# A change to a kernel

A Trainium2 kernel in raw Bass. Each change is traced through the code before it is run; then its result is given, and at the end why.

## The inputs

From the reference program:

~~~python
kernel_name = 'mk_conv_preact_d2_conv_nchw256_718ce3'
~~~

The reference program's inputs, by name, type and shape:

~~~text
x: float32 [4, 256, 64, 64]
L0_conv_w_off: float32 [27, 256, 3, 3]
L0_conv_b_off: float32 [27]
L0_conv_w_conv: float32 [256, 256, 3, 3]
L1_conv_w1: float32 [256, 256, 3, 3]
L1_conv_gamma1: float32 [256]
L1_conv_beta1: float32 [256]
L1_conv_w2: float32 [256, 256, 3, 3]
L1_conv_gamma2: float32 [256]
L1_conv_beta2: float32 [256]
~~~

## The kernel

This version passes the check below. Parts that the changes do not touch are left out, as marked.

~~~python
def build(nc, x, w_off, b_off, w_conv, w1, w2, bn_params, ident, group_avg, sel_hl, base, out):
    import concourse.bass as bass
    from concourse import mybir
    from contextlib import ExitStack
    F32, F32R, I32 = mybir.dt.float32, mybir.dt.float32r, mybir.dt.int32
    ALU, ACT, AX = mybir.AluOpType, mybir.ActivationFunctionType, mybir.AxisListType
    ds = bass.ds
    NB, C, H, W = 4, 256, 64, 64
    CT = C // 128
    TAPS = 9
    RC = 8
    PX = RC * W
    NR = H // RC
    NCH = NB * NR
    PT = PX // 128
# ... lines 16 to 20 left out
    tbl = [nc.dram_tensor(f"pixel_pairs{b}", (PAIR_ROWS, XP, 2, C), F32).ap() for b in range(NB)]
# ... lines 22 to 32 left out
    def need(eng, s, v):
        if not isinstance(v, int) or v > 0:
            eng.wait_ge(s, v)
# ... lines 36 to 41 left out
    def sb(stack, n, shape, dt=F32):
        return stack.enter_context(nc.sbuf_tensor(n, shape, dt))
    def ps(stack, n, shape, dt=F32):
        return stack.enter_context(nc.psum_tensor(n, shape, dt))
    with outer, names:
        qw = sb(outer, "qw", [128, CT, TAPS, C], F32R)
        bn1_stats = sb(outer, "bn1_stats", [128, CT, NCH, 6])
        po = sb(outer, "po", [128, 2, 2, CT, 10, W + 2], F32R)
        po_flat = po[:].rearrange("p q s t h w -> p (q s t h w)")
# ... lines 51 to 53 left out
        class Chunk:
            def __init__(self, b, r, r_half, p, first, last):
                self.b, self.r, self.p, self.first, self.last = b, r, p, first, last
                self.n, self.half = b * NR + r, b * (NR // 2) + r_half
                self.top = 1 if first else 0
                self.rows = 10 - (1 if first else 0) - (1 if last else 0)
                self.y0 = r * RC - (0 if first else 1)
# ... lines 61 to 73 left out
            for r in range(NR - peeled, NR):
                emit(r, r // 2, r % 2, False, r == NR - 1)
        one = ExitStack()
        with one:
# ... lines 78 to 89 stand in the diff
            posi = sb(one, "posi", [128, PT * 18], I32)
            mk = sb(one, "mk", [128, 2, PT * TAPS])
            quad = sb(one, "quad", [128, NR, NG], I32)
            wts = sb(one, "wts", [128, NR, 3 * NG])
            quad_c = sb(one, "quad_c", [128, 2, NG], I32)
            wts_c = sb(one, "wts_c", [128, 2, 3 * NG])
            xx = sb(one, "xx", [128, 4, CT, PX])
            xres, xz = xx[:, 0], xx[:, 3]
            V = xx[:, 1:3].rearrange("p t c x -> p t (c x)").rearrange("p t (j i w) -> p t j i w", j=4, w=W)
            x1c = sb(one, "x1c", [128, CT, PX])
# ... lines 100 to 106 stand in the diff
            st1 = sb(one, "st1", [128, CT, NR, 6])
            mv = sb(one, "mv", [128, CT, 2])
            gm = sb(one, "gm", [128, CT, 2])
            gsq = sb(one, "gsq", [128, CT])
# ... lines 111 to 117 left out
            pause = sb(one, "pause", [128, 2 * TAPS])
            scj = sb(one, "scj", [128, CT])
            bij = sb(one, "bij", [128, CT])
            psA = ps(one, "psA", [128, 512])
            psX = ps(one, "psX", [128, 512])
            psT = ps(one, "psT", [128, CT, PX])
            psD = ps(one, "psD", [128, CT, PX])
            psF = ps(one, "psF", [128, CT, PX])
            ps_yT, ps_om = psX[:, 0:C], psX[:, 256:256 + PT * 27]
            ps_gn0 = psX[:, 384:384 + 2 * CT]
            ps_gn1 = psX[:, 392:392 + 2 * CT]
# ... lines 129 to 134 stand in the diff
            w1_part = [xx[:, 1 + i].rearrange("p t x -> p (t x)")[:, 0:3 * C] for i in range(2)]
            pj = pl[:].rearrange("p q t r w -> p (q t r w)")[:, 0:2 * CT * 10 * (W + 2)].rearrange("p (q t h w) -> p q t h w", q=2, t=CT, h=10)
# ... lines 137 to 143 stand in the diff
            jt_posi = h1_flat[:, 936:936 + PT * 18].bitcast(I32)
            stage2 = G[:, 0:5, :].rearrange("p s c -> p (s c)")[:, 0:NW]
            above2 = G[:, 5:10, :].rearrange("p s c -> p (s c)")[:, 0:NW]
            raw_off = x1c[:].rearrange("p t x -> p (t x)")[:, 0:CT * TAPS * 27].rearrange(
                "p (t k j) -> p t k j", t=CT, k=TAPS)
# ... lines 149 to 159 left out
            s_gnst, s_gnmm, s_gnv, s_gnsq, s_gnok = sem("gn_moments"), sem("gn_group_sums"), sem("gn_var"), sem("gn_sqrt"), sem("gn_ready")
# ... lines 161 to 170 left out
            j_omc, j_om, j_sig, j_ix, j_idx = sem("j_om_evacuated"), sem("j_om_turned"), sem("j_om_ready"), sem("j_index_step"), sem("j_index_ready")
            o_load = [sem(f"o_x_loaded{i}") for i in range(2)]
            o_y, o_hi, o_split, o_conv = sem("o_y_ready"), sem("o_hi_ready"), sem("o_split_ready"), sem("o_conv_done")
            o_tr, o_yt, o_tw = sem("o_y_transposed"), sem("o_yT_ready"), sem("o_table_written")
            o_omc, o_om, o_sig, o_ix, o_idx = sem("o_om_evacuated"), sem("o_om_turned"), sem("o_om_ready"), sem("o_index_step"), sem("o_index_ready")
# ... lines 176 to 190 left out
            def schedule(eng, emit):
                for s in range(0, NB + 1):
                    def at(r, rh, p, first, last):
                        now = [Chunk(b, r, rh, p, first, last) if 0 <= b < NB else None for b in (s + 2, s + 1, s, s - 1)]
                        if last:
# ... lines 196 to 199 left out
                        f, before = now[3], None
                        if f and first and s > 1:
                            before = Chunk(s - 2, NR - 1, NR // 2 - 1, 1, False, True)
                        elif f and not first and s < NB:
# ... lines 204 to 211 stand in the diff
                return pl_b if s == NB and f.p else pl
            def acc_of(s, oc):
                return psD if s == NB and oc else psF
            def f_planes_step(f):
# ... lines 216 to 229 left out
            def _(sp):
                for dst, src in ((idn[:], ident), (gavg[:], group_avg)):
                    sp.dma_start(dst, src).then_inc(s_small, 16)
                for r in range(NR):
                    sp.dma_start(x_all[:, :, r * PX:(r + 1) * PX], rows_of(x, 0, r * RC, RC)).then_inc(h_load[r], 16)
                for dst, src in ((raw_off, w_off.rearrange("(t c) k j -> c t k j", c=128)), (selhl[:], sel_hl),
                                 (base_s[:].rearrange("p r i -> p (r i)"), base.rearrange("p r i -> p (r i)")), (gb[:], bn_params)):
                    sp.dma_start(dst, src).then_inc(s_const, 16)
                sp.wait_ge(s_zero, 2)
                sp.dma_start(boff[0:27, :], b_off.rearrange("(a o) -> a o", o=1)).then_inc(s_const, 16)
# ... lines 240 to 245 left out
                def load_z(z):
                    hold(sp, z_stat, z.n + CREDIT)
                    sp.dma_start(xz, rows_of(x, z.b, z.r * RC, RC)).then_inc(z_load[z.p], 16)
                def load_hz(r):
                    if r >= 4:
                        sp.wait_ge(z_stat, NR + CREDIT + r - 3)
                    sp.dma_start(xx[:, r % 4], rows_of(x, 1, r * RC, RC)).then_inc(hz_load[r % 4], 16)
# ... lines 253 to 261 left out
                def store_x1(b, r, n):
                    hold(sp, d_x1, n + 1 + CREDIT)
                    sp.dma_start(rows_of(x1_d, b, r * RC, RC), x1c[:]).then_inc(d_store, 16)
# ... lines 265 to 281 left out
                def write_table(b, r, src, done):
                    for h in range(2):
                        for up in range(2):
                            dst = tbl[b][ds(r * RC + h + 1 - up, PT, step=2), 1:1 + W, up, :]
                            sp.dma_start(dst.rearrange("t x c -> x t c"), src[64 * h:64 * h + 64, :, :]).then_inc(done, 16)
# ... lines 287 to 305 left out
                def emit(s, z, o, d, f, o2, f2, j, j2, fp, jp):
                    if z:
                        load_z(z)
                    if d:
                        hold(sp, d_x1, d.n + CREDIT)
                        sp.dma_start(xres, rows_of(x, d.b, d.r * RC, RC)).then_inc(d_xl[d.p], 16)
# ... lines 312 to 343 left out
                    for c in (fp, f if s == NB else None):
                        if c:
                            hold(sp, f_h, CT * (c.n + 1) + CREDIT)
                            sp.dma_start(rows_of(h1_d, c.b, c.r * RC, RC), h1c[:]).then_inc(f_store, 16)
# ... lines 348 to 359 left out
            def _(pool):
                pool.memset(ones[:], 1.0).then_inc(s_zero, 1)
                pool.memset(boff[:], 0.0).then_inc(s_zero, 1)
                pool.memset(xf[:], 0.0).then_inc(s_zero, 1)
                pool.memset(po[:].bitcast(F32), 0.0).then_inc(s_zero, 1)
                pool.memset(pl[:].bitcast(F32), 0.0).then_inc(s_zero, 1)
                pool.memset(eps_t[:], EPS).then_inc(s_zero, 1)
                def w2_ternary():
# ... lines 368 to 370 left out
                    pool.tensor_scalar(stage2, stage2, wall[:, 3:4], wall[:, 5:6], ALU.subtract, ALU.is_lt).then_inc(s_w2, 1)
                    pool.wait_ge(s_w2, 1)
                    pool.tensor_tensor(above2, above2, stage2, ALU.subtract).then_inc(s_w2, 1)
# ... lines 374 to 378 left out
                    pool.tensor_tensor(minus, both, g[1], ALU.subtract)
# ... lines 380 to 383 left out
                def emit(s, z, o, d, f, o2, f2, j, j2, fp, jp):
# ... lines 385 to 398 left out
                    hold(pool, d_tr, TAPS * (d.n - 1) + CREDIT)
                    pool.tensor_copy(quad_c[:, d.p, :], quad[:, ds(d.r, 1), :].rearrange("p r i -> p (r i)")).then_inc(d_qpick, 1)
                    hold(pool, d_qpick, d.n + 1)
                    for i in range(NG):
                        if i % PT == RING % PT:
                            hold(pool, d_tr, TAPS * d.n + (i - RING) // PT + 1 + CREDIT)
# ... lines 405 to 407 left out
                schedule(pool, emit)
            @block.scalar
            def _(act):
                act.wait_ge(s_zero, 6)
# ... lines 412 to 423 stand in the diff
                    act.activation(jt_om.rearrange("p t j -> p (t j)"), ps_jom, ACT.Copy).then_inc(j_sig, 1)
                    act.activation(jt_mk[:, 0, :].rearrange("p (t k) -> p t k", t=PT),
                                   ps_jom.rearrange("p (t j) -> p t j", t=PT)[:, :, 18:27], ACT.Sigmoid).then_inc(j_sig, 1)
                def jt_normalise(j):
                    act.wait_ge(j_load[j.p], 16 * j.half)
                    for t in range(CT):
                        v = xf[:, j.p, t, j.top:j.top + j.rows, :]
                        i = act.activation(v, v, ACT.Identity, bias=bij[:, t:t + 1], scale=scj[:, t:t + 1])
                    i.then_inc(j_y, 1)
                def head():
                    group_sqrt((0, 0))
                    act.wait_ge(s_gnok, 1)
                    def y_rows(r):
                        for t in range(CT):
                            v = x_all[:, t, r * PX:(r + 1) * PX]
                            i = act.activation(v, v, ACT.Identity, bias=bij[:, t:t + 1], scale=scj[:, t:t + 1])
                        i.then_inc(h_y, 1)
                    def turned(r):
                        for u in range(2):
# ... lines 443 to 445 left out
                            act.activation(yt_ring[r % 4][:, 2 * u:2 * u + 2, :].rearrange("p t c -> p (t c)"), psT[:, u, :], ACT.Copy).then_inc(h_yt, 1)
# ... lines 447 to 459 left out
                def om_turned(o):
                    act.wait_ge(o_om, o.n + 1)
                    need(act, o_idx, o.n)
                    act.activation(om[:].rearrange("p t j -> p (t j)"), ps_om, ACT.Copy).then_inc(o_sig, 1)
# ... lines 464 to 473 left out
                def emit(s, z, o, d, f, o2, f2, j, j2, fp, jp):
                    for k in range(TAPS):
                        if d and k > 0:
                            st_evac(d, k - 1)
                        if d:
                            if k == 0:
                                act.wait_ge(d_pick, d.n + 1)
                            for t in range(PT):
# ... lines 482 to 484 left out
                                act.activation(g, g, ACT.Copy, scale=wts_c[:, d.p, i:i + 1]).then_inc(d_scaled, 1)
# ... lines 486 to 489 left out
                        if o and 1 <= k < 1 + PT:
# ... lines 491 to 493 left out
                            act.activation(pixel_major(d, o)[:, k - 1, :], ps_yT, ACT.Copy).then_inc(o_yt, 1)
# ... lines 495 to 537 left out
                def st_evac(d, k):
                    need(act, d_tr, TAPS * d.n + k + 1 + CREDIT)
                    need(act, d_conv, TAPS * d.n + k - 2)
                    act.activation(ST[:, k % 3], psT[:], ACT.Copy).then_inc(d_st, 1)
                def planes_hi(s, f):
                    act.wait_ge(f_v, f.n + 1 + CREDIT)
                    act.wait_ge(f_conv, 4 * (f.n if s < NB or f.first else f.n - 1) + FC)
                    for t in range(CT):
                        i = act.activation(planes_of(s, f)[:, 0, t, :, 1:W + 1], V[:, t].rearrange("p j i w -> p (j i) w"), ACT.Copy)
                    i.then_inc(f_hi, 1)
                def h1_begin(s, f, oc):
                    act.wait_ge(f_conv, 4 * f.n + 2 * oc + 1 + FC)
                    act.wait_ge(f_store, 16 * f.n + CREDIT)
                    need(act, f_stat, CT * f.n)
                    act.activation(h1c[:, oc].rearrange("p (i y w) -> p y i w", y=2, w=W)[:, 0],
                                   acc_of(s, oc)[:, 0, 0:256].rearrange("p (i w) -> p i w", w=W), ACT.Copy).then_inc(f_begin, 1)
                def split_hi(o):
# ... lines 555 to 557 left out
                    for t in range(CT):
                        i = act.activation(po[:, o.p, 0, t, rows, 1:W + 1], xo[:, o.p, t, rows, :], ACT.Copy)
# ... lines 560 to 563 left out
                act.sem_inc(o_yt, PT * NR)
                act.sem_inc(o_omc, NR)
# ... lines 566 to 569 left out
            def _(dve):
                count = [0]
                def step(ins):
                    ins.then_inc(s_init, 1)
                    count[0] += 1
                    dve.wait_ge(s_init, count[0])
                for free in (f_v, f_h, o_split, d_x1, d_mac, z_stat):
                    dve.sem_inc(free, CREDIT)
                for done in (o_split, o_idx, z_stat):
                    dve.sem_inc(done, NR)
                dve.sem_inc(o_ix, IXS * NR)
# ... lines 581 to 589 stand in the diff
                    dve.tensor_reduce(wst[:, 1, part:part + 1], raw, AX.X, ALU.max)
                    return dve.tensor_reduce(wst[:, 2, part:part + 1], raw, AX.X, ALU.min)
                def weight_sums_ready(parts):
                    for m, op in enumerate((ALU.add, ALU.max, ALU.min)):
                        ins = dve.tensor_reduce(wst[:, m, 6:7], wst[:, m, 0:parts], AX.X, op)
                    step(ins)
                    dve.tensor_scalar(wst[:, 2, 6:7], wst[:, 2, 6:7], -1.0, None, ALU.mult).then_inc(s_wtr, 1)
                def weight_extremes(m):
                    dve.wait_ge(s_wrd, 2 * m + 1)
                    step(dve.tensor_reduce(wmm[:, 0:1], ps_w_row[m], AX.X, ALU.max))
                    dve.tensor_scalar(wmm[:, 1:3], idn[0:2, 0:2], wmm[:, 0:1], None, ALU.mult).then_inc(s_wtr, 1)
                def weight_limits(m):
                    dve.wait_ge(s_wrd, 2 * m + 2)
                    step(dve.tensor_copy(wall[:, 0:3], ps_w[m]))
                    step(dve.tensor_scalar(wall[:, 3:4], wall[:, 0:1], 1.0 / (C * C * TAPS), None, ALU.mult))
                    step(dve.tensor_tensor(wall[:, 1:2], wall[:, 1:2], wall[:, 3:4], ALU.subtract))
                    step(dve.scalar_tensor_tensor(wall[:, 2:3], wall[:, 2:3], -1.0, wall[:, 3:4], ALU.mult, ALU.subtract))
                    step(dve.tensor_tensor(wall[:, 4:5], wall[:, 1:2], wall[:, 2:3], ALU.subtract))
                    step(dve.tensor_scalar(wall[:, 4:5], wall[:, 4:5], 1.0 / 3.0, None, ALU.mult))
                    step(dve.tensor_tensor(wall[:, 5:6], wall[:, 2:3], wall[:, 4:5], ALU.add))
                    step(dve.tensor_tensor(wall[:, 6:7], wall[:, 1:2], wall[:, 4:5], ALU.subtract))
                def compare_w1(part):
                    t, y = part // 3, part % 3
                    raw, q = w1_part[part % 2], qw[:, t, 3 * y:3 * y + 3, :].rearrange("p k o -> p (k o)")
                    dve.tensor_scalar(q, raw, wall[:, 3:4], wall[:, 6:7], ALU.subtract, ALU.is_gt)
                    step(dve.tensor_scalar(raw, raw, wall[:, 3:4], wall[:, 5:6], ALU.subtract, ALU.is_lt))
                    dve.tensor_tensor(q, q.bitcast(F32), raw, ALU.subtract).then_inc(s_w1p, 1)
                def winograd_w1():
                    for t in range(CT):
# ... lines 619 to 621 left out
                        step(dve.tensor_scalar(mid, q[1].bitcast(F32), 0.5, None, ALU.mult))
                        dve.scalar_tensor_tensor(wino[:, t].rearrange("p k o -> p (k o)"), both, 0.5, mid, ALU.mult, ALU.subtract)
                        step(dve.scalar_tensor_tensor(q[1], both, 0.5, mid, ALU.mult, ALU.add))
                    dve.sem_inc(s_tern, 1)
                GS = 5
                def norm_moments(norm, stats):
                    c = NORMS.index(norm)
                    for t in range(CT):
                        ins = dve.bn_aggr(mv[:, t, :], stats[:, t].rearrange("p r s -> p (r s)"))
                    ins.then_inc(s_gsum, 1)
# ... lines 632 to 636 left out
                def norm_variance(norm):
# ... lines 638 to 643 left out
                    dve.tensor_tensor(gsq[:], gm[:, :, 1], gsq[:], ALU.subtract).then_inc(s_gch, 1)
                    dve.wait_ge(s_gch, GS * c + 4)
                    dve.tensor_scalar(gsq[:], gsq[:], 0.0, None, ALU.max).then_inc(s_gnv, 1)
                def norm_scale(norm, scale, bias):
                    c = NORMS.index(norm)
                    dve.wait_ge(s_gnsq, c + 1)
                    dve.reciprocal(scale, gsq[:]).then_inc(s_gch, 1)
                    dve.wait_ge(s_gch, GS * c + 5)
                    dve.scalar_tensor_tensor(bias, gm[:, :, 0], -1.0, scale, ALU.mult, ALU.mult).then_inc(s_gnok, 1)
# ... lines 653 to 682 left out
                def h1_rows(s, f, oc):
                    dve.wait_ge(f_begin, CT * f.n + oc + 1)
                    dve.wait_ge(f_conv, 4 * f.n + 2 * oc + 2 + FC)
                    acc = acc_of(s, oc)
# ... lines 687 to 691 left out
                    dve.wait_ge(f_part, CT * f.n + oc + 1)
                    dve.tensor_tensor(both, both, acc[:, :, 256:512].rearrange("p b (i w) -> p b i w", w=W), ALU.add).then_inc(f_h, 1)
                    dve.wait_ge(f_h, CT * f.n + oc + 1 + CREDIT)
                    dve.bn_stats(bn1_stats[:, oc, ds(f.n, 1), :].rearrange("p r s -> p (r s)"), h1c[:, oc, :]).then_inc(f_stat, 1)
                def finish_deform(b, r, n, p, half):
                    dve.wait_ge(d_conv, TAPS * (n + 1))
# ... lines 698 to 709 left out
                def indices(o, part, om, pos, posi, mk, sig, ix, idx):
                    c0 = [IXS * o.n + (IX0 if part else 0)]
                    def go(ins):
                        ins.then_inc(ix, 1)
# ... lines 714 to 737 left out
                    for q in range(2):
                        ins = dve.tensor_tensor(kt(w3[:, 1 + q, :]), yx(P, 1 - q), yx(Lf, 1 - q), ALU.mult)
# ... lines 740 to 767 left out
                def head():
# ... lines 769 to 777 left out
                    j0, j1 = Chunk(0, 0, 0, 0, True, False), Chunk(0, 1, 0, 1, False, False)
# ... lines 779 to 801 left out
                def emit(s, z, o, d, f, o2, f2, j, j2, fp, jp):
# ... lines 803 to 809 left out
                    for k in range(TAPS):
# ... lines 811 to 850 left out
                        if s == NB - 1 and k in (1, 3, 5) and (d.is_row(4) or d.is_row(5)):
                            part = k // 2 + (3 if d.is_row(5) else 0)
                            dve.wait_ge(s_w2l, 48 if d.is_row(4) else 96)
                            weight_sums(part, w2_part[k // 2]).then_inc(s_w2p, 1)
# ... lines 855 to 869 left out
                        if s == 0 and k == 3:
                            for r, p0, loaded in ((0, 0, 32), (3, 2, 64), (4, 4, 96)):
                                if d.is_row(r):
                                    dve.wait_ge(s_w1, loaded)
                                    for part in (p0, p0 + 1):
                                        weight_sums(part, w1_part[part % 2]).then_inc(s_w1p, 1)
# ... lines 876 to 902 left out
            def _(pe):
# ... lines 904 to 908 left out
                    pe.wait_ge(s_wtr, 2 * m + 2)
                    pe.matmul(ps_w[m][:, 0:1], ones[:], wst[:, 0, 6:7], start=True, stop=True)
                    pe.matmul(ps_w[m][:, 1:3], ones[0:2, :], wmm[:, 1:3], start=True, stop=True).then_inc(s_wrd, 1)
                def group_sums(norm):
# ... lines 913 to 926 stand in the diff
                    if bank == 0:
                        if oc == 0:
                            if s == 1 and f.first:
                                pe.wait_ge(s_tern, 1)
                            pe.wait_ge(f_split, f.n + 1)
                        pe.wait_ge(f_h, CT * f.n + CREDIT + (oc if s < NB else 0 if oc or f.first else -1))
                    for half, j in enumerate(((1, 0), (2, 3))[bank]):
                        for dx in range(3):
                            for t in range(CT):
                                w = wino[:, t, dx] if j == 2 else qw[:, t, (0, 3, None, 6)[j] + dx]
                                for part in range(2):
                                    ins = pe.matmul(acc[:, bank, half * 256:half * 256 + 256].rearrange("p (h w) -> p h w", w=W),
                                                    w[:, oc * 128:(oc + 1) * 128], p[:, part, t, 4 * j:4 * j + 4, dx:dx + W],
                                                    start=(dx == 0 and t == 0 and part == 0),
                                                    stop=(dx == 2 and t == CT - 1 and part == 1))
                    ins.then_inc(f_conv, 1)
                def deform_tap(d, k):
                    pe.wait_ge(d_st, TAPS * d.n + k + 1)
                    if k == 0:
                        need(pe, d_x1, d.n + CREDIT)
                    for oc in range(CT):
                        for t in range(CT):
                            ins = pe.matmul(psD[:, oc, :], wconv[:, t, k, oc * 128:(oc + 1) * 128], ST[:, k % 3, t, :],
                                            start=(k == 0 and t == 0), stop=(k == TAPS - 1 and t == CT - 1))
                    ins.then_inc(d_conv, 1)
                def turn_om(o):
                    pe.wait_ge(o_omc, o.n + 1)
# ... lines 954 to 970 stand in the diff
                    need(pe, j_sig, 2 * j.n)
                    for t in range(PT):
                        ins = pe.matmul(ps_jom[:, t * 27:(t + 1) * 27], jt_om_c[:, t * 128:(t + 1) * 128], selhl[:], start=True, stop=True)
                    ins.then_inc(j_om, 1)
                def head():
                    j0, j1 = Chunk(0, 0, 0, 0, True, False), Chunk(0, 1, 0, 1, False, False)
                    def turn(r):
                        pe.wait_ge(h_y, r + 1)
                        for u in range(2):
                            if r > 0:
                                pe.wait_ge(h_yt, 2 * (r - 1) + u + 1)
                            for m in range(2):
                                for c in range(CT):
                                    ins = pe.transpose(psT[:, u, (2 * m + c) * 128:(2 * m + c + 1) * 128],
                                                       x_all[:, c, r * PX + (2 * u + m) * 128:r * PX + (2 * u + m + 1) * 128], idn[:])
                            ins.then_inc(h_turn, 1)
                    group_sums((0, 0))
                    for r in range(3):
                        turn(r)
# ... lines 990 to 1003 stand in the diff
                        pe.wait_ge(s_wconv, 16)
                        pe.wait_ge(h_yt, 2 * NR)
                    if s == 0 and d.is_row(5):
                        pe.wait_ge(s_wtr, 2)
# ... lines 1008 to 1013 left out
                    for k in range(TAPS):
                        if f and f.first and k == 1:
                            if o:
                                pe.wait_ge(o_yt, PT * o.n + 1)
                            group_sums((1, f.b))
                            if o:
                                pe.wait_ge(s_gnv, NORMS.index((1, f.b)) + 1)
# ... lines 1021 to 1026 stand in the diff
                            need(pe, d_st, TAPS * d.n + k)
                            for t in range(PT):
                                for c in range(CT):
                                    ins = pe.transpose(psT[:, c, t * 128:(t + 1) * 128],
                                                       G[:, (PT * k + t) % RING, c * 128:(c + 1) * 128], idn[:])
                            ins.then_inc(d_tr, 1)
# ... lines 1033 to 1047 stand in the diff
                                pe.wait_ge(o_yt, PT * (o.n + 1))
                                if z and z.last:
                                    pe.wait_ge(s_gnv, NORMS.index((0, z.b)) + 1)
                                turn_om(o)
                            if k == 0:
                                need(pe, o_sig, 2 * o.n)
                            if k < PT:
                                need(pe, o_yt, PT * o.n + k)
                                for c in range(CT):
                                    ins = pe.transpose(ps_yT[:, c * 128:(c + 1) * 128],
                                                       xo[:, o.p, c, 1 + 2 * k:3 + 2 * k, :].rearrange("p h w -> p (h w)"), idn[:])
                                ins.then_inc(o_tr, 1)
                        if s == 0 and k == 7 and (d.is_row(4) or d.is_row(5)):
                            pe.wait_ge(o_omc, o.n + 1)
# ... lines 1062 to 1065 left out
                        for oc, bank in (F_UNITS_FIRST if f.first else F_UNITS).get(k, []) if f else []:
                            if k == 0:
                                if fp:
                                    f_unit(s - 1 if f.first else s, fp, oc, bank)
                            elif d:
                                f_unit(s, f, oc, bank)
                    if f and not d:
                        for oc in range(CT):
                            for bank in range(2):
                                f_unit(s, f, oc, bank)
                    if d:
                        deform_tap(d, TAPS - 1)
# ... lines 1078 to 1087 left out
        with two, names2:
# ... lines 1089 to 1161 left out
            def _(pool):
                for side in (0, W + 1):
                    for pieces in (lent, own):
                        ins = pool.memset(pieces[:, :, :, side:side + 1].bitcast(F32), 0.0)
                ins.then_inc(g_zero, 1)
# ... lines 1167 to 1175 left out
            def _(act):
                act.wait_ge(g_ag, 1)
                act.activation(sq[:], sq[:], ACT.Sqrt, bias=eps_t[:, 0:1]).then_inc(g_sq, 1)
                act.wait_ge(g_bn, 1)
                act.wait_ge(g_zero, 1)
                def emit(c):
                    act.wait_ge(g_load[c.p], 16 * (c.half + 1))
                    rows = slice(c.top, c.top + c.rows)
                    for t in range(CT):
                        i = act.activation(xg[:, c.p, t, rows, :], xg[:, c.p, t, rows, :], ACT.Relu,
                                           bias=bias_b[:, 0, t:t + 1], scale=scale_b[:, 0, t:t + 1])
# ... lines 1187 to 1194 left out
                act.activation(sq[:], sq[:], ACT.Sqrt, bias=eps_t[:, 0:1]).then_inc(g_sq, 1)
                act.wait_ge(g_bn, 2)
                with act.Fori(0, NEU // ESLOTS) as j:
                    def relu1(v):
                        act.wait_ge(e_lh[v], 32 * (j + 1))
                        act.wait_ge(e_mac, ESLOTS * j + v - 1 + CR)
                        for t in range(CT):
                            act.activation(ps_r1[:, v % 2, t], h1w[v][t], ACT.Relu,
                                           bias=bias_b[:, 0, t:t + 1], scale=scale_b[:, 0, t:t + 1]).then_inc(e_r1, 1)
# ... lines 1204 to 1215 left out
            def _(dve):
                def batch_norm(m, stats):
# ... lines 1218 to 1229 left out
                    dve.tensor_tensor(bias_b[:, m, :], gb[:, 2 * m + 1, :], bias_b[:, m, :], ALU.subtract).then_inc(g_bn, 1)
# ... lines 1231 to 1241 left out
                def rows_out(c):
                    dve.wait_ge(g_conv, c.n + 1 + CR)
                    dst = h2[:, :, ds(c.n * PX, PX)].rearrange("p t (i y w) -> p t i y w", y=2, w=W)
# ... lines 1245 to 1252 left out
                    dve.tensor_tensor(odd, odd, m[3], ALU.subtract).then_inc(g_h, 1)
# ... lines 1254 to 1294 left out
            def _(pe):
                def emit(c):
                    pe.wait_ge(g_split, c.n + 1 + CR)
                    pe.wait_ge(g_h, c.n - 1 + CR)
                    for j in range(PLANES):
                        for oc in range(CT):
                            for dx in range(3):
                                for t in range(CT):
                                    w = wino[:, t, dx] if j == 2 else qw[:, t, (0, 3, None, 6)[j] + dx]
                                    for part in range(2):
                                        i = pe.matmul(psG[:, c.p, oc, j, :].rearrange("p (h w) -> p h w", h=RP), w[:, oc * 128:(oc + 1) * 128],
                                                      pg(c.p, part, t)[:, RP * j:RP * (j + 1), dx:dx + W],
                                                      start=(dx == 0 and t == 0 and part == 0),
                                                      stop=(dx == 2 and t == CT - 1 and part == 1))
# ... lines 1309 to 1311 left out
def kernel(x, L0_conv_w_off, L0_conv_b_off, L0_conv_w_conv, L1_conv_w1, L1_conv_gamma1, L1_conv_beta1,
           L1_conv_w2, L1_conv_gamma2, L1_conv_beta2):
    import numpy as np
    import concourse.bacc as bacc
    from concourse import mybir
    from concourse.bass_utils import run_bass_kernel_spmd as run
    def by_input(w):
        w = np.asarray(w)
# ... lines 1320 to 1328 stand in the diff
    params = np.stack([np.asarray(v) for v in (L1_conv_gamma1, L1_conv_beta1, L1_conv_gamma2, L1_conv_beta2)])
    params = np.ascontiguousarray(params.reshape(4, 2, 128).transpose(2, 0, 1))
    ins = {"x": np.asarray(x), "w_off": by_input(L0_conv_w_off), "b_off": np.asarray(L0_conv_b_off),
           "w_conv": by_input(L0_conv_w_conv), "w1": by_input(L1_conv_w1), "w2": by_input(L1_conv_w2),
           "bn_params": params, "ident": eye, "group_avg": group, "sel_hl": sel, "base": grid}
    nc = bacc.Bacc("TRN2", target_bir_lowering=False, num_devices=1)
    args = [nc.dram_tensor(f"in_{n}", a.shape, mybir.dt.from_np(a.dtype), kind="ExternalInput").ap() for n, a in ins.items()]
    args.append(nc.dram_tensor("out", (4, 256, 64, 64), mybir.dt.float32, kind="ExternalOutput").ap())
    build(nc, *args)
    r = run(nc, [{f"in_{n}": a for n, a in ins.items()}], core_ids=[0])
    return r.results[0]["out"]
~~~

## The check

Each version is built for the chip and then run in the instruction-level simulator with its race detector on. The run must end, and the outputs must be finite and agree with the reference within bounds. A version can fail by a data race, a semaphore race, a deadlock, NaN or inf, wrong values, a read of memory that it has not written, or a refusal by the build. The simulator fills memory that was never written with NaN and refuses most reads of bytes that still belong to an earlier tile.

## Change 1, to the kernel above

~~~diff
--- before.py
+++ after.py
@@ -78,12 +78,12 @@
             G = sb(one, "G", [128, RING, 4 * C])
             ST = sb(one, "ST", [128, 3, CT, PX])
             wconv = sb(one, "wconv", [128, CT, TAPS, C])
-            woff = sb(one, "woff", [128, CT, TAPS, 64], F32R)
+            woff = sb(one, "woff", [128, CT, 3, 3, 64], F32R)
             xo = sb(one, "xo", [128, 2, CT, 10, W])
             xf = sb(one, "xf", [128, 2, CT, 10, W])
             pl = sb(one, "pl", [128, 2, CT, 16, W + 2], F32R)
             yT = sb(one, "yT", [128, PT, C])
-            om_c = sb(one, "om_c", [64, PX])
+            om_c = sb(one, "om_c", [128, PX])
             om = sb(one, "om", [128, PT, 27])
             base_s = sb(one, "base_s", [128, NR, PT * 18])
             pos = sb(one, "pos", [128, 3, PT * 18])
@@ -100,7 +100,7 @@
             h1c = sb(one, "h1c", [128, CT, PX])
             idn = sb(one, "idn", [128, 128])
             gavg = sb(one, "gavg", [128, 128])
-            selhl = sb(one, "selhl", [64, 27])
+            selhl = sb(one, "selhl", [128, 27])
             boff = sb(one, "boff", [64, 1])
             ones = sb(one, "ones", [128, 128])
             st0 = sb(one, "st0", [128, CT, NR, 6])
@@ -129,6 +129,7 @@
             ps_w_row = [psA[0:2, 0:128], psA[0:2, 0:128]]
             ps_w = [psA[:, 256:259], psA[:, 256:259]]
             ps_jom = psF[:, 1, 0:PT * 27]
+            ps_corner, ps_jcorner = psX[:, 400:400 + W], psF[:, 1, 128:128 + W]
             HW = NW // CT
             x_all = G[:].rearrange("p s c -> p (s c)")[:, 0:CT * H * W].rearrange("p (t x) -> p t x", t=CT)
             g_flat = G[:].rearrange("p s c -> p (s c)")
@@ -137,7 +138,7 @@
             pl_b = po_flat[:, 0:2 * CT * 16 * (W + 2)].rearrange("p (q t r w) -> p q t r w", q=2, t=CT, r=16)
             yt_ring = [ST[:, i].rearrange("p t x -> p (t x)").rearrange("p (t c) -> p t c", t=PT) for i in range(3)] + [yT]
             h1_flat = h1c[:].rearrange("p t x -> p (t x)")
-            jt_om_c = h1_flat[0:64, 0:PX]
+            jt_om_c = h1_flat[:, 0:PX]
             jt_om = h1_flat[:, PX:PX + PT * 27].rearrange("p (t j) -> p t j", t=PT)
             jt_pos = h1_flat[:, 640:640 + 3 * PT * 18].rearrange("p (i x) -> p i x", i=3)
             jt_mk = h1_flat[:, 864:864 + 2 * PT * TAPS].rearrange("p (i x) -> p i x", i=2)
@@ -204,8 +205,10 @@
                             before = f.before()
                         emit(s, *now, *then, *just[0:2], before, just[2])
                     walk(eng, at, 3 if 0 < s < NB - 1 else 5)
-            J_TAPS = {5: [0, 1], 6: [2, 3], 7: [4, 5], 8: [6, 7, 8]}
-            O_TAPS = {0: [0], 1: [1, 2], 2: [3, 4], 3: [5, 6], 4: [7, 8]}
+            PAIR, THIRD, CORNER = (0, 4, 5), (1, 2, 3), 6
+            OFF_UNITS = range(CORNER + 1)
+            J_UNITS = {5: [0, 1], 6: [2, 3], 7: [4], 8: [5, 6]}
+            O_UNITS = {0: [0], 1: [1], 2: [2, 3], 3: [4], 4: [5, 6]}
             F_UNITS = {0: [(1, 1)], 5: [(0, 0)], 6: [(0, 1)], 8: [(1, 0)]}
             F_UNITS_FIRST = {0: [(1, 1)], 6: [(0, 0), (0, 1)], 8: [(1, 0)]}
             def planes_of(s, f):
@@ -412,12 +415,16 @@
                 def group_sqrt(norm):
                     act.wait_ge(s_gnv, NORMS.index(norm) + 1)
                     act.activation(gsq[:], gsq[:], ACT.Sqrt, bias=eps_t[:, 0:1]).then_inc(s_gnsq, 1)
+                def off_evac(dst, acc, corner):
+                    act.activation(dst[0:64, :], acc[0:64, :], ACT.Identity, bias=boff[:, 0:1], scale=1.0)
+                    act.activation(dst[64:128, 0:PX - W], acc[64:128, W:PX], ACT.Copy)
+                    return act.activation(dst[64:128, PX - W:PX], corner[64:128, :], ACT.Copy)
                 def om_evac(o):
                     act.wait_ge(o_conv, o.n + 1 + CREDIT)
-                    act.activation(om_c[:], psA[0:64, :], ACT.Identity, bias=boff[:, 0:1], scale=1.0).then_inc(o_omc, 1)
+                    off_evac(om_c[:], psA[:], ps_corner).then_inc(o_omc, 1)
                 def jt_om_evac(j):
                     act.wait_ge(j_conv, j.n + 1)
-                    act.activation(jt_om_c, psF[0:64, 0, :], ACT.Identity, bias=boff[:, 0:1], scale=1.0).then_inc(j_omc, 1)
+                    off_evac(jt_om_c, psF[:, 0, :], ps_jcorner).then_inc(j_omc, 1)
                 def jt_om_turned(j):
                     act.wait_ge(j_om, j.n + 1)
                     need(act, j_idx, j.n)
@@ -581,9 +588,12 @@
                 step(dve.memset(woff[:].bitcast(F32), 0.0))
                 def offset_weights():
                     dve.wait_ge(s_const, 80)
-                    step(dve.tensor_copy(woff[:, :, :, 0:27], raw_off))
-                    for t in range(CT):
-                        i = dve.tensor_tensor(woff[:, t, :, 32:59], raw_off[:, t], woff[:, t, :, 0:27].bitcast(F32), ALU.subtract)
+                    by_dx = [raw_off[:, t].rearrange("p (y x) j -> p x y j", y=3) for t in range(CT)]
+                    for t in range(CT):
+                        i = dve.tensor_copy(woff[:, t, :, :, 0:27], by_dx[t])
+                    step(i)
+                    for t in range(CT):
+                        i = dve.tensor_tensor(woff[:, t, :, :, 32:59], by_dx[t], woff[:, t, :, :, 0:27].bitcast(F32), ALU.subtract)
                     i.then_inc(s_woff, 1)
                 def weight_sums(part, raw):
                     dve.tensor_reduce(wst[:, 0, part:part + 1], raw, AX.X, ALU.add)
@@ -913,14 +923,21 @@
                     pe.wait_ge(s_gnst, NORMS.index(norm) + 1)
                     pe.matmul(ps_gn1 if norm[0] else ps_gn0, gavg[:], mv[:].rearrange("p k m -> p (k m)"),
                               start=True, stop=True).then_inc(s_gnmm, 1)
-                def conv_tap(c, pad, w, acc, tap, first, last, m):
-                    dy, dx = tap // 3, tap % 3
-                    for oc in range(acc.shape[1]):
-                        for t in range(CT):
-                            for part in range(2):
-                                ins = pe.matmul(acc[:, oc, :].rearrange("p (h w) -> p h w", h=RC), w[:, t, tap, oc * m:(oc + 1) * m],
-                                                pad[:, c.p, part, t, dy:dy + RC, dx:dx + W],
-                                                start=(first and t == 0 and part == 0), stop=(last and t == CT - 1 and part == 1))
+                def off_unit(pad, acc, corner, unit):
+                    dx = unit - 3 if unit in (4, 5) else unit - 1 if unit in THIRD else 0
+                    for t in range(CT):
+                        for part in range(2):
+                            begin, end = t == 0 and part == 0, t == CT - 1 and part == 1
+                            if unit in PAIR:
+                                ins = pe.matmul(acc.rearrange("p (h w) -> p h w", h=RC), woff[:, t, dx, 0:2, :].rearrange("p y m -> p (y m)"),
+                                                pad[:, part, t, 0:RC, dx:dx + W], start=(dx == 0 and begin), stop=(dx == 2 and end))
+                            elif unit in THIRD:
+                                ins = pe.matmul(acc[0:64, :].rearrange("p (h w) -> p h w", h=RC), woff[:, t, dx, 2, :],
+                                                pad[:, part, t, 2:2 + RC, dx:dx + W], start=False, stop=False)
+                            else:
+                                for x in range(3):
+                                    ins = pe.matmul(corner, woff[:, t, x, 0:2, :].rearrange("p y m -> p (y m)"),
+                                                    pad[:, part, t, RC, x:x + W], start=(x == 0 and begin), stop=(x == 2 and end))
                     return ins
                 def f_unit(s, f, oc, bank):
                     acc, p = acc_of(s, oc), planes_of(s, f)
@@ -954,17 +971,14 @@
                     for t in range(PT):
                         ins = pe.matmul(ps_om[:, t * 27:(t + 1) * 27], om_c[:, t * 128:(t + 1) * 128], selhl[:], start=True, stop=True)
                     ins.then_inc(o_om, 1)
-                def jt_conv(j, tap):
-                    if tap == 0:
+                def jt_conv(j, unit):
+                    if unit == 0:
                         pe.wait_ge(j_split, j.n + 1)
                         need(pe, j_omc, j.n)
-                    dy, dx = tap // 3, tap % 3
-                    for t in range(CT):
-                        for part in range(2):
-                            ins = pe.matmul(psF[0:64, 0, :].rearrange("p (h w) -> p h w", h=RC), woff[:, t, tap, :],
-                                            pj[:, part, t, dy:dy + RC, dx:dx + W],
-                                            start=(tap == 0 and t == 0 and part == 0), stop=(tap == TAPS - 1 and t == CT - 1 and part == 1))
-                    if tap == TAPS - 1:
+                    if unit == CORNER:
+                        need(pe, j_sig, 2 * j.n)
+                    ins = off_unit(pj, psF[:, 0, :], ps_jcorner, unit)
+                    if unit == CORNER:
                         ins.then_inc(j_conv, 1)
                 def jt_turn_om(j):
                     pe.wait_ge(j_omc, j.n + 1)
@@ -990,14 +1004,14 @@
                     pe.wait_ge(s_woff, 1)
                     pe.wait_ge(s_const, 80)
                     for r in range(3, 6):
-                        for tap in range(3 * (r - 3), 3 * (r - 2)):
-                            jt_conv(j0, tap)
+                        for unit in OFF_UNITS[3 * (r - 3):3 * (r - 2)]:
+                            jt_conv(j0, unit)
                         turn(r)
                     turn(6)
                     jt_turn_om(j0)
                     turn(7)
-                    for tap in range(TAPS):
-                        jt_conv(j1, tap)
+                    for unit in OFF_UNITS:
+                        jt_conv(j1, unit)
                     group_sums((0, 1))
                 def emit(s, z, o, d, f, o2, f2, j, j2, fp, jp):
                     if s == 0 and d.first:
@@ -1021,6 +1035,7 @@
                         if z and z.last and k == 5:
                             if o:
                                 pe.wait_ge(o_yt, PT * (o.n + 1))
+                                pe.wait_ge(o_omc, o.n + 1)
                             group_sums((0, z.b))
                         if d:
                             need(pe, d_scaled, NG * d.n + PT * (k + 1) + CREDIT)
@@ -1033,15 +1048,17 @@
                             if k > 0:
                                 deform_tap(d, k - 1)
                         if o:
-                            for tap in O_TAPS.get(k, []):
-                                if tap == 0:
+                            for unit in O_UNITS.get(k, []):
+                                if unit == 0:
                                     pe.wait_ge(o_split, o.n + 1 + CREDIT)
                                     need(pe, o_omc, o.n)
-                                ins = conv_tap(o, po, woff, psA[0:64, :].rearrange("p (o x) -> p o x", o=1), tap, tap == 0, tap == TAPS - 1, 64)
-                                if tap == TAPS - 1:
+                                if unit == CORNER:
+                                    need(pe, o_yt, PT * (o.n + 1))
+                                ins = off_unit(po[:, o.p], psA[:], ps_corner, unit)
+                                if unit == CORNER:
                                     ins.then_inc(o_conv, 1)
-                            for tap in J_TAPS.get(k, []) if j else []:
-                                jt_conv(j, tap)
+                            for unit in J_UNITS.get(k, []) if j else []:
+                                jt_conv(j, unit)
                             if k == 2 and jp:
                                 jt_turn_om(jp)
                             if k == 6:
@@ -1320,9 +1337,9 @@
         return np.ascontiguousarray(w.reshape(w.shape[0], w.shape[1], 9).transpose(1, 2, 0))
     eye = np.eye(128, dtype=np.float32)
     group = np.kron(np.eye(16, dtype=np.float32), np.full((8, 8), 1 / 8, np.float32))
-    sel = np.zeros((64, 27), np.float32)
-    sel[np.arange(27), np.arange(27)] = 1
-    sel[32 + np.arange(27), np.arange(27)] = 1
+    sel = np.zeros((128, 27), np.float32)
+    for first in (0, 32, 64, 96):
+        sel[first + np.arange(27), np.arange(27)] = 1
     p, r, t, k = np.ix_(np.arange(128), np.arange(8), np.arange(4), np.arange(9))
     grid = np.stack([8 * r + 2 * t + p // 64 + k // 3, p % 64 + k % 3 + 0 * (r + t)], axis=-1)
     grid = np.ascontiguousarray(grid.reshape(128, 8, 72).astype(np.float32))
~~~

### Trace

1. Hunks in order.
   - `woff` is reshaped to [128, CT, 3, 3, 64]. `om_c` grows to [128, PX] and `selhl` to [128, 27].
   - `ps_corner` is psX columns 400:464. `ps_jcorner` is psF bank 1, columns 128:192.
   - `jt_om_c` covers all 128 partitions.
   - Seven units replace nine taps, through `O_UNITS` and `J_UNITS`.
   - `off_evac` performs three ACT reads.
   - `offset_weights` writes in (x, y) order.
   - `off_unit` replaces `conv_tap`, and `jt_conv` gains a `j_sig` wait.
   - The head loops run over `OFF_UNITS`.
   - PE gains an `o_omc` wait before `group_sums((0, z.b))` and an `o_yt` wait before the corner.
   - `sel` on the host has four identity blocks.

2. Arithmetic. A pair unit multiplies pad rows 0:8 by 128 columns: 0:64 for dy=0 and 64:128 for dy=1. Output row y with dy=1 needs pad row y+1, so the lower half holds it at accumulator row y+1. `dst[64:128, 0:PX - W]` from `acc[64:128, W:PX]` supplies rows 0 to 6. Row 7 needs pad row 8, which is `RC` in the corner unit. The third unit uses pad rows 2:10 for dy=2. The dx values are unit 0 → 0, 4 → 1, 5 → 2, and units 1, 2, 3 → 0, 1, 2. All nine taps appear once.

3. Bias and selection. `boff` is added only to 0:64. Its rows 27:64 are zero from the memset, since only 0:27 is loaded. `sel` sums rows 0, 32, 64 and 96 plus j, so bias counts once. Gap rows 27:32 and 59:64 come from zeroed `woff`, and they meet zero rows of `sel`. Values close.

4. Weights. `by_dx[t]` is x, y, j with strides 27, 81, 1. The destination `woff[:, t, :, :, 0:27]` is indexed x, y, j, and `woff[:, t, dx, 0:2, :]` therefore selects dy 0 and 1. The operands have three free dims, and the Trainium skill's DVE scalar-operand page describes the tensor-tensor layout as three 3-D patterns. Both inputs start at partition 0. `step(i)` follows the second copy, and DVE is a strict FIFO queue, with that completion awaited before the first subtract. The memset of five dims is contiguous; `po[:]`, with six, is cleared in the same form. Lhs (y m) is a contiguous run of 128.

5. Accumulation flags in psA. Unit 0, t=0, part=0 has start=True with 128 columns, so all four quadrants of the bank are cleared, then written. Units 1 to 3 use start=False on partitions 0:64, whose bits are set. Units 4 and 5 add over all 128; the stop falls on dx=2. Does anything else start a group in psA between units 0 and 5? The printed `ps_w` matmul sits at k == 7 behind `pe.wait_ge(o_omc, o.n + 1)`; units run at k 0 to 4. None in the printed lines.

6. Flags in psX. The corner issues 12 matmuls back to back, starting only at x=0, t=0, part=0. Its clear affects the bits of `ps_yT`, `ps_om` and the gn columns, but those are transposes and single start/stop matmuls, with no partial sum open. Columns: ps_om ends at 364, gn0 at 388, gn1 at 396, and the corner runs 400 to 464, inside 512. In psF bank 1, `ps_jom` ends at 108, below 128, and is also single-shot.

7. Bank conflict: does the corner write psX while ACT or DVE reads it? At k=4, `need(pe, o_yt, PT * (o.n + 1))` covers all four `ps_yT` reads. Old `ps_om` reads were covered by `need(pe, o_sig, 2 * o.n)` at k=0. gn1 reads were covered by `pe.wait_ge(s_gnv, ...)` at k=1, and the reads of gn0 sums formed at k=5 by the same wait at k=6 of that step. For o.n = 8 the first target is 36 on `o_yt`: 32 from `act.sem_inc(o_yt, PT * NR)` plus four evacuations.

8. The reverse: does PE write psX while ACT reads the corner? The next psX writes are `group_sums((0, z.b))` at k=5, now behind `o_omc >= o.n + 1`; `turn_om`, which waits the same; and next-chunk transposes at k=0, after unit 0 waited `o_omc >= o.n`. `group_sums((1, f.b))` at k=1 also follows that unit-0 wait. The increment rides on the third activation, the corner read, and ACT is strict FIFO, so the two earlier reads are behind it too. Closed.

9. psF side. `need(pe, j_sig, 2 * j.n)` keeps j's corner off the previous `ps_jom` reads. j_sig gets two increments per chunk: j0 needs 0, j1 needs 2. Unit 0's `need(pe, j_omc, j.n)` frees the previous corner. `jt_turn_om(j)` waits `j_omc >= j.n + 1` before writing bank 1. No f_unit overlaps in step 0, since f is batch s-1.

10. Deadlock at k=4? PE has issued transposes k=0 to 3 and the d transposes of tap 4. ACT at its k=4 does `st_evac(d, 3)`, needing d_tr of tap 3, scales tap 4, then evacuates `ps_yT` for k-1=3. None needs PE beyond that corner. The pixel-major buffer's own waits at lines 491-493 are left out.

11. Deadlock at k=5? PE waits `o_omc` before transposing tap 5. ACT must reach `om_evac(o)` without `st_evac(d, 5)`, which ACT performs at its k=6. If the call stood at ACT's k=6 or later, the two would block. Its call line lies in the omitted 495-537. The conv ends at PE's k=4 and the turn waits at k=6, so a call at ACT's k=5 fits between. Not shown, so it remains a risk.

12. Head: j1's corner waits for j0's `jt_om_turned`, which needs j_om from the earlier `jt_turn_om(j0)` and `need(act, j_idx, 0)`, a no-op. `turn(7)` is issued before it. ACT's order at 447-459 is not shown; only a turn of j0 placed behind something later than j1's conv would block. Slices: r=3 → 0:3, r=4 → 3:6, r=5 → unit 6. All seven run.

13. Operands and memory. ACT slices start at partitions 0 and 64; PSUM to SBUF is allowed. All of `om_c` is written: 0:64 in full, 64:128 columns 0:448 and 448:512. psA partitions 64:128, columns 0:64, and corner partitions 0:64 are written and not read. `jt_om_c` ends at column 512, where `jt_om` begins. No per-partition SBUF growth arises, because the widened tiles keep their row lengths.

14. Weighing. No fault follows from the printed lines. The riskiest new access is the psX corner, closed by the `o_yt` wait before it and the `o_omc` wait before `group_sums`. The residue is a hang at k=5 if ACT evacuates late. The forecast is a pass.

Verdict before the run: it passes the check (chance of passing: 83 in 100).

### Result

The version passed the check. It also gave the right result on a Trainium2 chip.

## Why change 1 passed

A near version failed with a data race:

~~~text
PsumBankConflict: PSUM bank conflict (core 0): Activation READ(psX) and the earlier PE WRITE(psX) both use PSUM bank 1, partitions 64-95, and nothing orders them: the earlier instruction is PE instruction #1582 and engine Activation is only synchronized with PE instructions through #1581.
Prior Instruction I-19629 :  PE Matmult wait:S[gn_moments]>=3 out=[dt.float32@psX_set+384:[[512, 128], [1, 4]]] in=[dt.float32@mv_set:[[4, 128], [1, 4]], dt.float32@gavg_set:[[128, 128], [1, 128]]] start_tensor_calc=True stop_tensor_calc=True tile_size=(128, 128) tile_position=(0, 0)  update:S[gn_group_sums]++1
[cut]
~~~

From that version to this one:

~~~diff
--- before.py
+++ after.py
@@ -1036,4 +1036,5 @@
                             if o:
                                 pe.wait_ge(o_yt, PT * (o.n + 1))
+                                pe.wait_ge(o_omc, o.n + 1)
                             group_sums((0, z.b))
                         if d:
~~~

The easiest place to break is psX, one 512-column bank. The change puts `ps_corner` at columns 400 to 463, and the last activation of `off_evac` reads `corner[64:128, :]`. At k == 5 PE runs `group_sums((0, z.b))`, whose `ps_gn0` starts at column 384 of the same bank. The columns are disjoint. The Trainium skill's PSUM page says any two engines on one bank and 32-partition quadrant collide even at disjoint columns, so the accesses must be ordered.

The added `pe.wait_ge(o_omc, o.n + 1)` does that: `off_evac(...).then_inc(o_omc, 1)` rides on the corner read. The near version lacks only this line. Its message names PE instruction #1582, the matmul to psX+384 that updates `gn_group_sums`, against an Activation read of psX on partitions 64-95, with Activation synchronized through #1581. #1581 is likely the corner unit that increments `o_conv`. Of this chunk's psX reads by Activation, the existing `o_yt` wait covers only those of `ps_yT`. In the kernel before the change `om_evac` read psA alone, so no such pair existed.

The opposite direction is held by `need(pe, o_yt, PT * (o.n + 1))` before the corner; removing it was not run.

The trace in hindsight. The forecast was right. Step 8 decided it: it found `o_omc` as the line that keeps `group_sums((0, z.b))` behind the corner read, the pair the near version's message shows. Recounts agree: seven units cover nine taps, 12 corner matmuls, target 36 for o.n = 8. Step 11 rested on the left-out call of `om_evac`, step 12 on ACT's unseen head order, and step 9's claim about step 0 on unseen j scheduling. The pass settles the deadlock doubts of steps 11 and 12 for this build, and the chip also gave the right result.

To carry over. When a change places a new accumulator in a PSUM bank that other matmuls already use, check that each later PE write to that bank waits for the new accumulator's read, even at disjoint columns, and that the reading engine can reach that read without any PE work queued behind the wait.
